# A change to a kernel

A Trainium2 kernel in raw Bass. Each change is traced through the code before it is run; then its result is given, and at the end why.

## The kernel

This version passes the check below. Parts that the changes do not touch are left out, as marked.

~~~python
from contextlib import ExitStack
import concourse.bass as bass
from concourse import mybir
F32 = mybir.dt.float32
F32R = mybir.dt.float32r
I32 = mybir.dt.int32
ALU = mybir.AluOpType
ACT = mybir.ActivationFunctionType
AX = mybir.AxisListType
P = 128
B = 2
ROWS = 1024
H = 256
KT = H // P
T = B * ROWS
C = 16
TOK = H // C
WIN = 8
HD = C // 2
NE = 16
TOP = 6
I = 176
# ... lines 23 to 25 left out
BT = T // NBLK
TILES = BT // P
SHARED = -(-SI // P)
UNITS = SHARED * NBLK
UP = 2 * KT * P
WTILE = UP + H
LN_EPS = 1e-5
COMBO = 3 * HD * P
NT = T * TOP // P + NE - 1
# ... lines 35 to 47 stand in the diff
MARKS = (5, 9, 12, 14, 15, 16)
PARTS = 7
READY = {0: MARKS[0] * TOP, MARKS[0] * TOP - NE + 1: MARKS[1] * TOP, MARKS[1] * TOP - NE + 1: TOK * TOP}
DONE = {first: min(mark * TOP + NE - 1, NT) for first, mark in zip((0,) + MARKS[1:], MARKS[1:])}
C_QKV, C_PROJ, C_GATE = 0, 3 * C, 4 * C
C_ROW = C_GATE + KT * NE
R_BIAS, R_LNW, R_LNB, R_PB, R_CW, R_CB = 0, NE, NE + C, NE + 2 * C, NE + 3 * C, NE + 3 * C + 6 * HD
CONSTS = C_ROW + R_CB + 1
WARM_UP, KEEP_WARM = 22, 10
VISITS = C // 2
# ... lines 58 to 60 left out
QKV_JOBS = B * WIN * 2
# ... lines 62 to 75 left out
XN_OUT_AT = 32
FULL = T * TOP // P
PROJECTIONS_AT = {91 + j: (j,) for j in range(8)}
PROJECTION_WEIGHTS_AT = range(85, 89)
NORM_AT = 100
# ... lines 81 to 96 stand in the diff
    return quota_until(t + 1) - quota_until(t)
def late_jobs(s):
    if s not in range(5):
        return (), (), ()
    n = FIRST_JOBS + 2 * s
# ... lines 102 to 111 left out
    def add(self, k=1):
# ... lines 113 to 115 left out
def build(nc, x, wall, wexp, consts, out):
    ctx = ExitStack()
    with ctx:
        cursor = [16512]
        def at(name, shape, dt=F32, offset=None):
            size = 4
            for n in shape[1:]:
                size *= n
            if offset is None:
                offset = cursor[0]
                cursor[0] += -(-size // 32) * 32
            return nc.alloc_sbuf_tensor_at(name, shape, dt, offset=offset)
        def sem(name):
# ... lines 129 to 135 stand in the diff
        upto_c = at("upto_c", [P, NE, TOK], F32R, prod_at + 1792 * 4)
        sc = at("sc", [P, HD * P])
# ... lines 138 to 150 stand in the diff
        pad_row = at("pad_row", [1, NE], I32)
        blk_at = cursor[0]
        blk_hi = at("blk_hi", [P, 3 * C * WIN], F32R)
        blk_lo = at("blk_lo", [P, 3 * C * WIN], F32R)
        spare = at("spare", [P, WIDE * H], F32, blk_at)
        assert cursor[0] == blk_at + 4 * WIDE * H
        q_at = cursor[0]
        qkv = at("qkv", [P, 2 * B * COMBO])
        after_q, cursor[0] = cursor[0], q_at + 2 * COMBO * 4
        raw_at = cursor[0]
        raw = at("raw", [P, SHARED, WTILE])
        w_lo = at("w_lo", [P, SHARED, WTILE], F32R, raw_at)
# ... lines 163 to 168 stand in the diff
        t_at = cursor[0]
        xT_hi = at("xT_hi", [P, KT, T], F32R)
        xT_lo = at("xT_lo", [P, KT, T], F32R)
        after_t, cursor[0] = cursor[0], t_at
        xg = at("xg", [P, RING, XW])
        assert cursor[0] <= t_at + T * 4
        cursor[0] = t_at + T * 4
        y_s = at("y_s", [P, YRING, H])
        pblk = at("pblk", [P, P])
# ... lines 178 to 190 stand in the diff
        wrec = at("wrec", [P, NE * REC])
        after_w, cursor[0] = cursor[0], wrec_at + TAIL * REC * 4
        sil_at = cursor[0]
# ... lines 194 to 199 stand in the diff
        selm = at("selm", [P, TOK * NE], F32R)
        ediag = at("ediag", [P, P], F32R)
        whole = at("whole", [P, (len(MARKS) + 1) * NE], I32)
        assert cursor[0] <= after_w, cursor[0] - after_w
        cursor[0] = after_w
# ... lines 205 to 209 left out
        x_in = [sem(f"x_in{i}") for i in range(len(XCHUNKS))]
        cst_in, xn_out = sem("cst_in"), sem("xn_out")
        tail_zeros, pads_ok, pad_zeros = sem("tail_zeros"), sem("pads_ok"), sem("pad_zeros")
        xn_in, out_sp, out_act, w_in, tail_in = sem("xn_in"), sem("out_sp"), sem("out_act"), sem("w_in"), sem("tail_in")
        raw_in = [sem(f"raw_in{i}") for i in range(SHARED)]
        sent = [sem(f"sent{i}") for i in range(LANES)]
# ... lines 216 to 221 stand in the diff
        proj_ok, gw_ok, blk_ok, tp, hi_ok, lo_ok = sem("proj_ok"), sem("gw_ok"), sem("blk_ok"), sem("tp"), sem("hi_ok"), sem("lo_ok")
        lt_ps, lt_sb, both_ok, logit_ps, sig_ok = sem("lt_ps"), sem("lt_sb"), sem("both_ok"), sem("logit_ps"), sem("sig_ok")
        qkv_ps, qkv_ok, qkv_odd = sem("qkv_ps"), sem("qkv_ok"), sem("qkv_odd")
        tables, tri_ok, sel_ok, prefix_ps, ediag_ok, erow_ps, rows_ok = (
            sem("tables"), sem("tri_ok"), sem("sel_ok"), sem("prefix_ps"), sem("ediag_ok"), sem("erow_ps"), sem("rows_ok"))
        slots_ok, weights_ok, norm_ok = sem("slots_ok"), sem("weights_ok"), sem("norm_ok")
        wsplit_hi, wsplit_lo = sem("wsplit_hi"), sem("wsplit_lo")
        g_ps, u_ps, sil_ok, m_ok, ihi_ok, ilo_ok, ilo_dve = (
            sem("g_ps"), sem("u_ps"), sem("sil_ok"), sem("m_ok"), sem("ihi_ok"), sem("ilo_ok"), sem("ilo_dve"))
        d_ok, y_ok = sem("d_ok"), sem("y_ok")
        first_ps, second_ps, xt_sb, gate_ok, mid_ok, it_sb, y_sb = (
            sem("first_ps"), sem("second_ps"), sem("xt_sb"), sem("gate_ok"), sem("mid_ok"), sem("it_sb"), sem("y_sb"))
        step, sub_ok, exp_ok, att_ok, attx_ok = sem("step"), sem("sub_ok"), sem("exp_ok"), sem("att_ok"), sem("attx_ok")
        at_ps, at_sb, z_ps, z_sb, sq_ok = sem("at_ps"), sem("at_sb"), sem("z_ps"), sem("z_sb"), sem("sq_ok")
        var_ok, dev_ok = sem("var_ok"), sem("dev_ok")
        row = cst[:, C_ROW:CONSTS]
        begins = sc[:, 0:5 * (PARTS + 1) * NE].rearrange("p (n e) -> p n e", n=5)
        seg = sc[:, HD * P - TOK * NE:]
        begins_left = sc[:, 5 * (PARTS + 1) * NE:HD * P - TOK * NE]
        xw = xrow[:, :].rearrange("p (c w) -> p c w", w=XW)
# ... lines 242 to 244 left out
        SC, VAL, PAIR, GS, GR, BEAT, EIGHT, SUM, ONE, TWO = 0, 256, 512, 896, 960, 1024, 1280, 1408, 1536, 1792
        MORE, SAME, COUNT = 512, 768, 1024
        prodf = prod[:, :, :].rearrange("p a b -> p (a b)")
        def area(a, n):
            return prodf[:, a:a + n]
        def ce(a):
            return area(a, 256).rearrange("p (c e) -> p c e", e=NE)
        def lane_runs():
# ... lines 253 to 259 stand in the diff
            both = sum(m in SHARED_NORMS for m in range(n + 1))
            engine.wait_ge(xn_ok, 2 * (n + 1) - both)
            if n in SHARED_NORMS:
                engine.wait_ge(xn_odd, both)
        def lt_bank(n):
# ... lines 265 to 271 left out
        def qkv_home(bt, i, jh, br):
            c0 = (bt * 2 + br) * COMBO
            home = qkv[:, c0:c0 + COMBO].rearrange("p (t d k) -> p t d k", t=3, d=HD)
            if br == 0:
                return home[:, :, :, i * 16 + jh * 8:i * 16 + jh * 8 + 8]
            return home.rearrange("p t d (j i) -> p i t d j", i=WIN)[:, i, :, :, jh * 8:jh * 8 + 8]
        def rounds(t, later):
            return t + later + 3
        def landed(engine, lanes, n):
            for i, lane in enumerate(lanes):
                if len(range(i, n, LANES)):
                    engine.wait_ge(lane, 16 * len(range(i, n, LANES)))
        def zero_tiles(engine, t0, t1, done):
            engine.dma_start(xs_dram[t0 * P:t1 * P, :].rearrange("(t p) w -> p t w", p=P),
                             zrow[:, :].unsqueeze(1).to_broadcast([P, t1 - t0, XW])).then_inc(done, 16)
# ... lines 287 to 289 left out
        def load_x(engine, n, b_of):
            c0, c1 = XCHUNKS[n]
            for run, b, r in lane_runs():
                if b == b_of:
                    engine.dma_start(yacc[run, c0 * H:c1 * H].rearrange("p (c w) -> p c w", w=H),
                                     x[b].rearrange("(c r) w -> r c w", c=C)[r, c0:c1, :]).then_inc(x_in[n], 16)
        def store_out(engine, i, b, done):
            c0, c1 = OUT_CHUNKS[i]
            engine.wait_ge(norm_ok, (c1 - 1) // TILES + 1)
            engine.wait_ge(added, TOP * sum(first < c1 for first, _ in GROUPS))
            for run, b_of, r in lane_runs():
                if b_of == b:
                    engine.dma_start(out[b].rearrange("(c r) w -> r c w", c=C)[r, c0:c1, :],
                                     yacc[run, c0 * H:c1 * H].rearrange("p (c w) -> p c w", w=H)).then_inc(done, 16)
        block = ctx.enter_context(nc.Block())
        @block.sync
        def _(sp):
            for n in range(len(XCHUNKS)):
                load_x(sp, n, 0)
                if n == 1:
# ... lines 310 to 316 stand in the diff
            sp.wait_ge(pads_ok, 1)
            sp.wait_ge(tail_zeros, 16)
            regs = [sp.alloc_register(f"pad_at{i}") for i in range(4)]
            for e in range(0, NE, 4):
                nc.sync.load(regs, pad_row[0:1, e:e + 4])
                for reg in regs:
                    row0 = nc.sync.snap(reg, min_val=0, max_val=NT * P)
                    sp.dma_start(xs_dram[bass.ds(row0, P), :], zrow[:, :]).then_inc(pad_zeros, 16)
            sp.wait_ge(d_ok, UNITS)
            sp.wait_ge(erow_ps, 1)
            sp.wait_ge(rows_ok, 2)
            sp.wait_ge(weights_ok, 1)
            sp.wait_ge(m_ok, UNITS)
            sp.dma_start(wrec[:, TAIL * REC:], wexp[:, TAIL * REC:]).then_inc(tail_in, 16)
            sp.wait_ge(qkv_ps, QKV_JOBS - WIN)
            def load_tile(t):
                if t in READY:
                    landed(sp, sent, READY[t])
                if t >= RING:
                    sp.wait_ge(mid_ok, t - RING + 1)
                sp.dma_start(xg[:, t % RING, :], xs_dram[t * P:(t + 1) * P, :]).then_inc(xg_in[t % RING], 16)
# ... lines 338 to 350 stand in the diff
                if XN_AT <= t < XN_AT + 2 * 4:
                    sp.wait_ge(attx_ok, 16)
                    sp.wait_ge(xn_out, 16 * 8)
                    run, b, r = lane_runs()[t - XN_AT]
                    sp.dma_start(xn2[run, :], xn_dram[ROWS * b:ROWS * (b + 1), :].rearrange("(k m) w -> k (m w)", m=TOK)[r]
                                 ).then_inc(xn_in, 16)
            for i in range(len(OUT_CHUNKS)):
# ... lines 358 to 370 stand in the diff
            nc.gpsimd.affine_select(out=mask8[:, :], in_=mask8[:, :], compare_op=ALU.is_ge, fill=0.0, base=0,
                                    pattern=[[-C, WIN]], channel_multiplier=1).then_inc(gen, 1)
            pool.wait_ge(gen, 4)
            nc.gpsimd.affine_select(out=mask8[:, :], in_=mask8[:, :], compare_op=ALU.is_ge, fill=0.0, base=C - 1,
                                    pattern=[[C, WIN]], channel_multiplier=-1).then_inc(masks, 1)
            def power(q):
                c0, c1 = XCHUNKS[q]
                pool.wait_ge(stat, q + 1)
                nc.gpsimd.tensor_tensor(rstd[:, c0:c1], mv[:, c0:c1, 1], expo[:, 0:c1 - c0], ALU.pow).then_inc(rstd_ok, 1)
                pool.wait_ge(rstd_ok, q + 1)
                nc.gpsimd.tensor_tensor(mv[:, c0:c1, 0], mv[:, c0:c1, 0], rstd[:, c0:c1], ALU.mult).then_inc(shift_ok, 1)
# ... lines 382 to 391 left out
                                        ).then_inc(ilo_ok, 1)
            nc.gpsimd.memset(prod[:, 1, 0:P], 1.0).then_inc(gen, 1)
            nc.gpsimd.memset(seg[:, :], 1.0).then_inc(gen, 1)
            nc.gpsimd.iota(lane_f[:, :], [[0, 1]], base=0, channel_multiplier=1,
                           allow_small_or_imprecise_dtypes=True).then_inc(tables, 1)
# ... lines 397 to 402 stand in the diff
            split_lo(0)
            for m in range(1, SHARED):
                split_hi(m)
                split_lo(m)
            for u in range(LO_POOL):
# ... lines 408 to 411 left out
            for n in range(TOK * TOP):
                c, k = divmod(n, TOP)
                if n % (4 * TOP) == 0:
                    pool.wait_ge(slots_ok, c // 4 + 1)
                landed_one = n - (FLIGHT_AHEAD if n < PACED else FLIGHT)
                if landed_one >= 0:
                    pool.wait_ge(sent[landed_one % LANES], 16 * (landed_one // LANES + 1))
                if (n - PACED) * 3 // 5 > 0:
                    pool.wait_ge(mid_ok, (n - PACED) * 3 // 5)
                o = c * KEEP + k
# ... lines 422 to 442 stand in the diff
                act.wait_ge(raw_in[m], 16)
                nc.scalar.activation(w_hi[:, m, :], raw[:, m, :], ACT.Copy).then_inc(wsplit_hi, 1)
            def norm(n):
                act.wait_ge(shift_ok, [q for q in range(len(XCHUNKS)) if XCHUNKS[q][0] <= 2 * n][-1] + 1)
                for c in (2 * n,) if n in SHARED_NORMS else (2 * n, 2 * n + 1):
                    nc.scalar.activation(xw[:, c, 0:H], yacc[:, c * H:(c + 1) * H], ACT.Identity, bias=mv[:, c, 0:1],
                                         scale=rstd[:, c:c + 1]).then_inc(xn_ok, 1)
            def high(n):
                act.wait_ge(tp, n + 1)
                nc.scalar.activation(xT_hi[:, :, 2 * n * P:(2 * n + 2) * P].rearrange("p k (c l) -> p c k l", c=2),
                                     bank(n).rearrange("p (c k l) -> p c k l", c=2, k=KT), ACT.Copy).then_inc(hi_ok, 1)
# ... lines 454 to 458 left out
            def qkv_store(n):
                bt, i, jh = job(n)
                act.wait_ge(qkv_ps, n + 1)
                src = job_bank(n)[:, 0:3 * C * WIN].rearrange("p (t r d j) -> p r t d j", t=3, r=2, j=WIN)
# ... lines 463 to 465 left out
            def exponentials(b):
                act.wait_ge(sub_ok, b + 1)
                nc.scalar.activation(sc[:, :], sc[:, :], ACT.Exp, scale=HD ** -0.5).then_inc(exp_ok, 1)
# ... lines 469 to 472 left out
                nc.scalar.activation(sil[:, u % SILS, :], guA[u % 2][:, :], ACT.Silu).then_inc(sil_ok, 1)
            def hi(u):
                if u >= 2:
                    act.wait_ge(d_ok, u - 1)
# ... lines 477 to 483 stand in the diff
            norm(0)
            norm(1)
            high(0)
            for n in range(2, VISITS):
# ... lines 488 to 498 left out
            nc.scalar.activation(area(SC, 256), misc[0][:, 0:TOK * NE], ACT.Sigmoid).then_inc(sig_ok, 1)
            for u in range(UNITS):
                first, second, last = late_jobs(u - 2)
                silu(u)
                for n in range(FIRST_JOBS) if u == 1 else first:
# ... lines 504 to 511 left out
            act.wait_ge(rows_ok, 2)
# ... lines 513 to 520 left out
            def gate(t):
                act.wait_ge(first_ps, t + 1)
                if t >= 2:
                    act.wait_ge(mid_ok, t - 1)
# ... lines 525 to 530 left out
            def result(t):
                if t + 2 in EXP_AT and t:
                    act.wait_ge(y_sb, t)
                act.wait_ge(second_ps, rounds(t, 3))
                if t >= YRING:
                    act.wait_ge(put[t % YRING], 16 * (t // YRING))
                elif t == 0:
                    act.wait_ge(qkv_ps, QKV_JOBS)
                nc.scalar.activation(y_s[:, t % YRING, :], ps_y[:, t % 2 * 2 * H:t % 2 * 2 * H + H], ACT.Copy).then_inc(y_sb, 1)
            def late_step(t):
                for b, piece in ATTX_AT.get(t, ()):
# ... lines 542 to 545 left out
                    act.wait_ge(att_ok, b + 1)
# ... lines 547 to 552 left out
                    some = slice(2 * piece, 2 * piece + 2)
                    nc.scalar.activation(dst[:, some], src[:, some], ACT.Copy).then_inc(attx_ok, 1)
# ... lines 555 to 563 left out
                if t == NORM_AT:
                    act.wait_ge(var_ok, 1)
                    nc.scalar.activation(prod[:, 0, 0:2 * P], mx[:, :, :].rearrange("p h t -> p (h t)"), ACT.Sqrt).then_inc(dev_ok, 1)
# ... lines 567 to 590 left out
        def _(pe):
# ... lines 592 to 622 left out
            def qkv_job(n):
# ... lines 624 to 633 left out
                if n == EARLY_JOBS + 1:
                    pe.wait_ge(rows_ok, 2)
# ... lines 636 to 678 left out
            def down(u):
                tile, b = u % SHARED, u // SHARED
                first, final = tile == 0, tile == SHARED - 1
# ... lines 682 to 730 left out
            def gate_up_tile(t, record):
                pe.wait_ge(xt_sb, t + 1)
                if t >= 2:
                    pe.wait_ge(mid_ok, t - 1)
# ... lines 735 to 738 left out
            def middle(t):
                pe.wait_ge(mid_ok, t + 1)
                if t >= 2:
                    pe.wait_ge(y_sb, t - 1)
# ... lines 743 to 776 left out
            pe.wait_ge(rows_ok, 2)
            sets = [[pe.alloc_register(f"w_of{s}_{i}") for i in range(4)] for s in range(2)]
            held = {}
# ... lines 780 to 786 left out
            for t in range(NT + 3):
                if t < NT:
                    if t % 4 == 0:
                        group = sets[t // 4 % 2]
# ... lines 791 to 800 left out
                if t + 2 < NT:
# ... lines 802 to 808 left out
        def _(dve):
            mine = Tally()
            def do(ins):
                ins.then_inc(step, 1)
                mine.add()
            def settle(but=0):
                dve.wait_ge(step, mine.value() - but)
# ... lines 816 to 818 left out
            def norms(q):
                c0, c1 = XCHUNKS[q]
                dve.wait_ge(x_in[q], 16 * 8)
                for j in range(c0, c1):
                    do(nc.vector.bn_stats(stats[:, j, :], yacc[:, j * H:(j + 1) * H]))
                settle()
                for j in range(c0, c1):
                    do(nc.vector.bn_aggr(mv[:, j, :], stats[:, j, :]))
                settle()
                do(nc.vector.tensor_scalar(mv[:, c0:c1, 0], mv[:, c0:c1, 0], -1.0, None, ALU.mult))
                nc.vector.tensor_scalar_add(mv[:, c0:c1, 1], mv[:, c0:c1, 1], LN_EPS).then_inc(stat, 1)
            def low(n):
                dve.wait_ge(hi_ok, n + 1)
                wide = slice(2 * n * P, (2 * n + 2) * P)
                nc.vector.tensor_tensor(xT_lo[:, :, wide].rearrange("p k (c l) -> p c k l", c=2),
                                        bank(n).rearrange("p (c k l) -> p c k l", c=2, k=KT),
                                        xT_hi[:, :, wide].bitcast(F32).rearrange("p k (c l) -> p c k l", c=2), ALU.subtract
                                        ).then_inc(lo_ok, 1)
            def norm(n):
                dve.wait_ge(shift_ok, [q for q in range(len(XCHUNKS)) if XCHUNKS[q][0] <= 2 * n][-1] + 1)
                c = 2 * n + 1
                nc.vector.tensor_scalar(xw[:, c, 0:H], yacc[:, c * H:(c + 1) * H], rstd[:, c:c + 1], mv[:, c, 0:1], ALU.mult, ALU.add
# ... lines 841 to 844 left out
            def gate_weights():
                dve.wait_ge(cst_in, 16)
                gate = cst[:, C_GATE:C_GATE + KT * NE].rearrange("p (k e) -> p k e", k=KT)
                do(nc.vector.tensor_copy(gw[:, :, 0:NE], gate))
                settle()
                nc.vector.tensor_tensor(gw[:, :, NE:2 * NE], gate, gw[:, :, 0:NE].bitcast(F32), ALU.subtract).then_inc(gw_ok, 1)
            def qkv_weights():
                dve.wait_ge(masks, 2)
                blk = area(PAIR, 3 * C * WIN)
                tt(blk.rearrange("p (c j) -> p c j", j=WIN),
                   cst[:, C_QKV:C_QKV + 3 * C].unsqueeze(2).to_broadcast([P, 3 * C, WIN]),
                   mask8[:, :].unsqueeze(1).to_broadcast([P, 3 * C, WIN]), ALU.mult)
                settle()
                do(nc.vector.tensor_copy(blk_hi[:, :], blk))
                settle()
# ... lines 860 to 866 stand in the diff
                    do(nc.vector.tensor_scalar(mean, mean, 1.0 / C, None, ALU.mult))
                    settle()
                    do(nc.vector.tensor_scalar(part, part, mean, None, ALU.subtract))
                yield
                tt(pblk[:, :].rearrange("p (j c) -> p j c", c=C),
                   cst[:, C_PROJ:C_PROJ + C].unsqueeze(1).to_broadcast([P, WIN, C]),
                   mask8[:, :].unsqueeze(2).to_broadcast([P, WIN, C]), ALU.mult)
                do(nc.vector.tensor_scalar(ones[:, :], ident[0:2, :], 0.0, 1.0, ALU.mult, ALU.add))
                yield
                hi_row, lo_row = (mx[0:2, 1, n * C:(n + 1) * C] for n in range(2))
                do(nc.vector.tensor_copy(prow[:, 0:C], row[0:2, R_PB:R_PB + C]))
                tt(lo_row, row[0:2, R_PB:R_PB + C], prow[:, 0:C].bitcast(F32), ALU.subtract)
                yield
                do(nc.vector.tensor_scalar(hi_row, prow[:, 0:C].bitcast(F32), ident[0:2, 0:1], None, ALU.mult))
                settle()
                do(nc.vector.tensor_scalar(lo_row, lo_row, ident[0:2, 1:2], None, ALU.mult))
                settle()
# ... lines 884 to 890 stand in the diff
            def ranks(values, n, dst):
                beats = area(BEAT, TOK * n * n).rearrange("p (c e f) -> p c e f", c=TOK, e=n)
                for e in range(n):
                    mine_e = values[:, :, e:e + 1]
                    if e:
                        do(nc.vector.tensor_tensor(beats[:, :, e, 0:e], values[:, :, 0:e],
                                                   mine_e.to_broadcast([P, TOK, e]), ALU.is_ge))
                    else:
                        settle()
                    do(nc.vector.tensor_tensor(beats[:, :, e, e:n], values[:, :, e:n],
                                               mine_e.to_broadcast([P, TOK, n - e]), ALU.is_gt))
# ... lines 902 to 905 left out
            def eights(values):
                settle()
                for c in range(TOK):
                    do(nc.vector.max(area(EIGHT + c * KEEP, KEEP), values[:, c, :]))
                    if c % 4 == 3:
                        yield
            def routing():
                dve.wait_ge(tri_ok, 1)
                dve.wait_ge(sig_ok, 1)
                do(nc.vector.tensor_tensor(ce(VAL), ce(SC), row[:, R_BIAS:R_BIAS + NE].unsqueeze(1).to_broadcast([P, TOK, NE]),
                                           ALU.add))
                yield
                v = area(VAL, 256).rearrange("p (n f) -> p n f", f=4)
                pr = area(PAIR, 384).rearrange("p (n s) -> p n s", s=6)
# ... lines 920 to 925 left out
                do(nc.vector.tensor_reduce(area(GS, 64), pr, AX.X, ALU.max))
                yield
                gr = area(GR, 64)
                for _ in ranks(area(GS, 64).rearrange("p (c g) -> p c g", g=4), 4, gr.rearrange("p (c g) -> p c g", g=4)):
# ... lines 930 to 933 left out
                tt(v, v, gr.unsqueeze(2).to_broadcast([P, 64, 4]), ALU.mult)
                yield
                for _ in eights(ce(VAL)):
                    yield
                sixth = area(EIGHT, KEEP * TOK).rearrange("p (c k) -> p c k", k=KEEP)[:, :, TOP - 1:TOP].to_broadcast([P, TOK, NE])
                settle()
                do(nc.vector.tensor_tensor(ce(MORE), ce(VAL), sixth, ALU.is_gt))
                do(nc.vector.tensor_tensor(ce(SAME), ce(VAL), sixth, ALU.is_equal))
                yield
                settle()
                do(nc.vector.tensor_reduce(area(SUM, TOK), ce(MORE), AX.X, ALU.add))
                do(nc.vector.tensor_tensor_scan(area(COUNT, 256), seg[:, :], area(SAME, 256), 0.0, ALU.mult, ALU.add))
                yield
                tt(ce(COUNT), ce(COUNT), area(SUM, TOK).unsqueeze(2).to_broadcast([P, TOK, NE]), ALU.add)
                settle()
                do(nc.vector.scalar_tensor_tensor(area(SAME, 256), area(COUNT, 256), TOP + 0.5, area(SAME, 256), ALU.is_lt, ALU.mult))
                yield
                settle()
                nc.vector.tensor_tensor(selm[:, 0:TOK * NE], area(MORE, 256), area(SAME, 256), ALU.add).then_inc(sel_ok, 1)
                yield
                chosen = selm[:, 0:TOK * NE].bitcast(F32)
                total, comb = area(SUM, TOK), ce(ONE)
                dve.wait_ge(sel_ok, 1)
                by_expert = area(COUNT, 256)
                do(nc.vector.tensor_tensor(by_expert.rearrange("p (e c) -> p c e", c=TOK), ce(MORE), ce(SAME), ALU.add))
                settle()
                nc.vector.tensor_tensor_scan(upto_c[:, :, :].rearrange("p e c -> p (e c)"), seg[:, :], by_expert, 0.0, ALU.mult, ALU.add
# ... lines 961 to 974 stand in the diff
                upto, tiles, begin, shift, work = (begins[:, i, :] for i in range(5))
                every_part = slice(NE, (PARTS + 1) * NE)
                dve.wait_ge(prefix_ps, 1)
                do(nc.vector.tensor_copy(whole[:, 0:2 * NE], counts[:, 0:2 * NE]))
# ... lines 979 to 999 left out
                inner, end, base = (begins_left[0:1, a:b] for a, b in ((0, (PARTS - 1) * NE), ((PARTS - 1) * NE, PARTS * NE),
                                                                      (PARTS * NE, (PARTS + 1) * NE)))
                do(nc.vector.tensor_tensor(inner.rearrange("p (n e) -> p n e", e=NE),
                                           upto[0:1, NE:PARTS * NE].rearrange("p (n e) -> p n e", e=NE),
                                           upto[0:1, PARTS * NE:].unsqueeze(1).to_broadcast([1, PARTS - 1, NE]), ALU.is_lt))
                do(nc.vector.tensor_scalar(base, upto[0:1, PARTS * NE:], 1.0, float(P), ALU.max, ALU.mult))
# ... lines 1006 to 1011 left out
                nc.vector.tensor_tensor(pad_row[:, :], end, base, ALU.add).then_inc(pads_ok, 1)
                yield
                def every(ap, n):
                    return ap[:, n * NE:(n + 1) * NE].unsqueeze(1).to_broadcast([P, TOK, NE])
                dve.wait_ge(weights_ok, 1)
                pos = misc[0][:, 0:TOK * NE].rearrange("p (c e) -> p c e", e=NE)
                beyond = (VAL, MORE, SAME, COUNT, ONE, SC)
                for n, to in enumerate(beyond):
                    do(nc.vector.tensor_tensor(ce(to), pos, every(tiles, n + 1), ALU.is_ge))
                    yield
                do(nc.vector.tensor_tensor(ce(TWO), pos, every(shift, 1), ALU.add))
                yield
                settle(1)
                for n, to in enumerate(beyond):
                    do(nc.vector.tensor_tensor(ce(to), ce(to), every(work, n + 2), ALU.mult))
                    yield
                settle(3)
                do(nc.vector.tensor_tensor(ce(TWO), ce(TWO), ce(beyond[0]), ALU.add))
                do(nc.vector.tensor_tensor(ce(beyond[1]), ce(beyond[1]), ce(beyond[2]), ALU.add))
                yield
                settle(2)
                do(nc.vector.tensor_tensor(ce(beyond[3]), ce(beyond[3]), ce(beyond[4]), ALU.add))
# ... lines 1034 to 1044 left out
                for c in range(TOK):
                    do(nc.vector.max(area(EIGHT + c * KEEP, KEEP), ce(TWO)[:, c, :]))
                    if c % 4 == 3:
                        some = slice((c - 3) * KEEP, (c + 1) * KEEP)
# ... lines 1049 to 1065 left out
            def tile_experts():
                dve.wait_ge(weights_ok, 1)
                dve.wait_ge(erow_ps, 1)
                nc.vector.tensor_scalar(w_row[:, :], misc[0][0:1, 384:384 + RT], float(REC), None, ALU.mult).then_inc(rows_ok, 1)
                nc.vector.tensor_scalar(e_row[:, :], misc[0][0:1, 384:384 + RT], float(H), None, ALU.add).then_inc(rows_ok, 1)
# ... lines 1071 to 1078 left out
            def y_sum(b):
                dve.wait_ge(d_ok, SHARED * (b + 1))
                for j in range(TILES):
                    c = TILES * b + j
                    acc = yacc[:, c * H:(c + 1) * H]
                    last = nc.vector.scalar_tensor_tensor(acc, ps_y[:, j * H:(j + 1) * H], row[:, R_LNB + c:R_LNB + c + 1], acc,
# ... lines 1085 to 1110 left out
            def attention():
                kwq = "p (k w q) -> p k w q"
                for b in range(2 * B):
# ... lines 1114 to 1145 left out
                    nc.vector.tensor_tensor(sk, sk, tm.unsqueeze(1).to_broadcast([P, WIN, P]), ALU.subtract).then_inc(sub_ok, 1)
# ... lines 1147 to 1173 left out
                    for n in range(0, WIN, 2):
# ... lines 1175 to 1183 left out
                        else:
                            nc.vector.tensor_tensor(q, q, prod[:, 1, :], ALU.add).then_inc(att_ok, 1)
                        yield
                    dve.wait_ge(att_ok, b + 1)
            def middle(t, weight):
                dve.wait_ge(gate_ok, t + 1)
                nc.vector.scalar_tensor_tensor(inter_s[:, t % 2, :], guA[t % 2][:, I:2 * I], xg[:, t % RING, bass.ds(weight, 1)],
                                               gate_s[:, t % 2, :], ALU.mult, ALU.mult).then_inc(mid_ok, 1)
# ... lines 1192 to 1200 left out
            def tile_result(t):
                if t:
                    dve.wait_ge(y_sb, t)
                dve.wait_ge(second_ps, rounds(t, 3))
                if t >= YRING:
                    dve.wait_ge(put[t % YRING], 16 * (t // YRING))
                nc.vector.tensor_copy(y_s[:, t % YRING, :], ps_y[:, t % 2 * 2 * H:t % 2 * 2 * H + H]).then_inc(y_sb, 1)
            Zt = Z.rearrange("p (t c) -> p t c", c=C)
            var = mx[:, :, :].rearrange("p h t -> p (h t)")
            dev, newton = prod[:, 0, 0:2 * P], prod[:, 1, 0:2 * P]
            def projected(j):
                dve.wait_ge(sq_ok, j + 1)
                nc.vector.tensor_tensor(Zt[:, 32 * j:32 * j + 32, :], misc[j % 2][:, :].rearrange("p (t c) -> p t c", c=C),
                                        row[:, R_LNW:R_LNW + C].unsqueeze(1).to_broadcast([P, 32, C]), ALU.mult).then_inc(z_sb, 1)
                do(nc.vector.tensor_reduce(var[:, 32 * j:32 * j + 32],
                                           xrow[:, j * 512:(j + 1) * 512].rearrange("p (t c) -> p t c", c=C), AX.X, ALU.add))
            def normalise():
                settle()
                nc.vector.tensor_scalar(var, var, 1.0 / C, LN_EPS, ALU.mult, ALU.add).then_inc(var_ok, 1)
# ... lines 1220 to 1232 left out
                xt = xn2.rearrange("p (t c) -> p t c", c=C)
                for b in range(NBLK):
                    some = slice(TILES * b, TILES * b + TILES)
                    part = Zt[:, :, some]
                    acc = yacc[:, b * 1024:(b + 1) * 1024].rearrange("p (c t) -> p c t", c=TILES)
                    tt(part, part, dev.unsqueeze(2).to_broadcast([P, 2 * P, TILES]), ALU.mult)
                    yield
                    tt(part, part, xt[:, :, some], ALU.add)
                    yield
                    settle()
                    dve.wait_ge(added, sums.value())
                    nc.vector.tensor_tensor(acc, acc, part.rearrange("p t c -> p c t"), ALU.add).then_inc(norm_ok, 1)
                    parts.add()
                    yield
            sums, parts = Tally(), Tally()
# ... lines 1248 to 1259 stand in the diff
            for u in range(-1, UNITS):
                if u >= 0:
                    mult(u)
                for _ in range(ROUTE_PLAN.get(u, 0)):
                    next(route, None)
# ... lines 1265 to 1270 left out
                if u == ROWS_AT + 2:
                    assert next(route, None) is None
                    tile_experts()
                for _ in range(HEADS_PLAN.get(u, 0)):
                    next(heads)
            y_sum(NBLK - 1)
            zeros_left(dve)
            for i in range(EARLY_JOBS // 4):
                qkv_store(EARLY_JOBS + 4 * i + 3)
                next(heads)
            assert AHEAD == sum(HEADS_PLAN.values()) + EARLY_JOBS // 4
# ... lines 1282 to 1284 left out
            sets = [[dve.alloc_register(f"weight_of{s}_{i}") for i in range(4)] for s in range(2)]
            dve.wait_ge(rows_ok, 2)
            for t in range(NT):
                if t % 4 == 0:
                    group = sets[t // 4 % 2]
                    nc.vector.load(group, e_row[0:1, t:t + 4])
                    held = [nc.vector.snap(r, min_val=H, max_val=H + NE - 1) for r in group]
                if t - 1 in EXP_AT and t >= 2:
                    tile_middle(t - 2)
                middle(t, held[t % 4])
# ... lines 1295 to 1298 left out
                for _ in range(attention_quota(t)):
                    next(heads)
                if t in PROJECTION_WEIGHTS_AT:
                    next(weights, None)
                for j in PROJECTIONS_AT.get(t - 1, ()):
                    projected(j)
                for n in ADD_AT.get(t, ()):
                    add_results(n)
                if t >= NORM_AT:
                    next(late)
            assert next(heads, None) is None
            for i, _ in enumerate(late):
                if i % 2:
                    add_results(sums.value())
            for n in range(sums.value(), len(FETCHES)):
                add_results(n)
EXP_AT = {next(t for t in range(1, NT) if quota_until(t - 1) >= sum(WINDOW_OPS[:b]) + 17 - AHEAD): b for b in range(2 * B)}
# ... lines 1316 to 1350 left out
~~~

## The check

Each version is built for the chip and then run in the instruction-level simulator with its race detector on. The run must end, and the outputs must be finite and agree with the reference within bounds. A version can fail by a data race, a semaphore race, a deadlock, NaN or inf, wrong values, a read of memory that it has not written, or a refusal by the build. The simulator fills memory that was never written with NaN and refuses most reads of bytes that still belong to an earlier tile.

## Change 1, to the kernel above

~~~diff
--- before.py
+++ after.py
@@ -35,13 +35,18 @@
 RT = NT + 1
 KEEP = 8
 REC = KT * 2 * I + 2 * H
-XW = H + NE
+XW = H + 2 * NE
+NOWHERE = 1e6
 RING = 7
 LEAD = 4
 LANES = 6
-FLIGHT_AHEAD, FLIGHT = 3, 3
-PACED = 40
+FLIGHT_AHEAD, FLIGHT = 2, 3
+PACED = 36
 YRING = 4
+HOME_FROM = 38
+YBACK = 6
+IDS = 8
+DIRECT = NT - YRING
 WINDOW_OPS = (41, 41, 41, 41)
 AHEAD = 11
 SENT_BY = 32
@@ -81,16 +86,16 @@
 GROUPS = ((0, 3), (3, 6), (6, 9), (9, 12), (12, 14), (14, 15), (15, 16))
 WIDE = 3
 FETCHES = tuple((first, last, k) for first, last in GROUPS for k in range(TOP))
-FEW, PLACES = 4, 7
+PLACES = 5
 ADD_AT = {}
-for _n in range(24):
-    ADD_AT.setdefault(76 + 14 * _n // 9, []).append(_n)
-def place_of(n):
-    return n % FEW if n < 2 * FEW else n % PLACES
-def before_at(n):
-    return next((m for m in range(n - 1, -1, -1) if place_of(m) == place_of(n)), None)
-def fetched(n):
-    return sum(last - first for first, last, _ in (FETCHES[m] for m in range(n + 1) if place_of(m) == place_of(n)))
+for _n in range(30):
+    ADD_AT.setdefault(87 + _n if _n < 18 else 105 + (_n - 18) // 2 if _n < 24 else 109 + (_n - 24) // 3, []).append(_n)
+def home_at(s):
+    return HOME_FROM + 2 * s // 3
+def back_at(s):
+    return max(home_at(s), s + 4)
+def read_at(n):
+    return next((t for t, some in ADD_AT.items() if n in some), NT + 3)
 def quota_until(t):
     return min(sum(WINDOW_OPS) - AHEAD, 7 * min(t, SENT_BY) // 4 + (19 * max(t - SENT_BY, 0) + 9) // 10)
 def attention_quota(t):
@@ -129,7 +134,8 @@
             return ctx.enter_context(nc.semaphore(name))
         xn_dram = nc.dram_tensor("xn_dram", [T, H], F32).ap()
         xs_dram = nc.dram_tensor("xs_dram", [(NT + 1) * P, XW], F32).ap()
-        y_dram = nc.dram_tensor("y_dram", [NT * P, H], F32).ap()
+        y_dram = nc.dram_tensor("y_dram", [DIRECT * P, H], F32).ap()
+        y_home = nc.dram_tensor("y_home", [T * TOP, H], F32).ap()
         yacc = at("yacc", [P, TOK * H])
         prod_at = cursor[0]
         prod = at("prod", [P, 2, HD * P])
@@ -138,13 +144,7 @@
         cst = at("cst", [P, CONSTS])
         ident = at("ident", [P, P])
         mask8 = at("mask8", [P, WIN])
-        stats = at("stats", [P, TOK, 6])
-        mv = at("mv", [P, TOK, 2])
-        rstd = at("rstd", [P, TOK])
-        expo = at("expo", [P, 8])
-        idle = at("idle", [P, 1])
-        gw = at("gw", [P, KT, 2 * NE], F32R)
-        lane_f = at("lane_f", [P, 1])
+        home_i = at("home_i", [P, LANES], I32)
         slot_i = at("slot_i", [P, KEEP * TOK], I32)
         w_row = at("w_row", [1, RT], I32)
         e_row = at("e_row", [1, RT], I32)
@@ -163,6 +163,13 @@
         w_hi = at("w_hi", [P, SHARED, WTILE], F32R)
         in_hi = at("in_hi", [P, 2, BT], F32R)
         zrow = at("zrow", [P, XW])
+        lane_f = at("lane_f", [P, 1])
+        stats = at("stats", [P, TOK, 6])
+        mv = at("mv", [P, TOK, 2])
+        rstd = at("rstd", [P, TOK])
+        expo = at("expo", [P, 8])
+        idle = at("idle", [P, 1])
+        first_f = at("first_f", [P, TOK])
         assert cursor[0] <= after_q, cursor[0] - after_q
         cursor[0] = after_q
         xrow = at("xrow", [P, C * XW])
@@ -178,13 +185,15 @@
         prow = at("prow", [2, P], F32R)
         ones = at("ones", [2, P], F32R)
         mx = at("mx", [P, 2, P])
+        ids = at("ids", [P, 2, IDS, NE])
         assert cursor[0] <= t_at + 2 * T * 4
         cursor[0] = t_at + 2 * T * 4
         xgT = at("xgT", [P, 2, KT * P])
         gate_s = at("gate_s", [P, 2, I])
         inter_s = at("inter_s", [P, 2, I])
         interT = at("interT", [HALF, 2, 2 * P])
-        gat = at("gat", [P, FEW - 1, WIDE * H])
+        y_back = at("y_back", [P, YBACK, H])
+        gat = at("gat", [P, WIDE * H])
         assert cursor[0] <= after_t, cursor[0] - after_t
         cursor[0] = after_t
         wrec_at = cursor[0]
@@ -194,6 +203,7 @@
         sil = at("sil", [P, SILS, BT])
         in_lo = at("in_lo", [P, SILS, BT], F32R, sil_at)
         lt = at("lt", [2 * NE, LTS, 2 * P], F32, sil_at)
+        gw = at("gw", [P, KT, 2 * NE], F32R)
         both = at("both", [2 * NE, NE])
         tri = at("tri", [P, P], F32R)
         all1 = at("all1", [P, P], F32R)
@@ -216,6 +226,9 @@
         xg_in = [sem(f"xg_in{i}") for i in range(RING)]
         put = [sem(f"put{i}") for i in range(YRING)]
         got = [sem(f"got{i}") for i in range(PLACES)]
+        back = [sem(f"back{i}") for i in range(YBACK)]
+        home = [sem(f"home{i}") for i in range(LANES)]
+        ids_in, home_ok = [sem(f"ids_in{i}") for i in range(2)], sem("home_ok")
         added = sem("added")
         masks, zeros, gen, stat = sem("masks"), sem("zeros"), sem("gen"), sem("stat")
         rstd_ok, shift_ok, xn_ok, xn_odd = sem("rstd_ok"), sem("shift_ok"), sem("xn_ok"), sem("xn_odd")
@@ -253,7 +266,7 @@
             return [(slice(32 * a + b, 32 * a + 32, 2), b, slice(a, 64, 4)) for a in range(4) for b in range(B)]
         def by_lane(table, b, r):
             return table[ROWS * b:ROWS * (b + 1), :].rearrange("(c r) w -> r c w", c=C)[r]
-        places = [gat[:, i, :] for i in range(FEW - 1)] + [spare[:, :], sc[:, 0:WIDE * H]] + [prod[:, i, H:H + WIDE * H] for i in range(2)]
+        places = [gat[:, :], spare[:, :], sc[:, 0:WIDE * H]] + [prod[:, i, H:H + WIDE * H] for i in range(2)]
         def bank(n):
             return (misc[1][:, :], ps_y[:, 0:2 * H], ps_y[:, 2 * H:4 * H])[n % 3]
         def normed(engine, n):
@@ -310,7 +323,7 @@
                     sp.dma_start(cst[:, :], consts).then_inc(cst_in, 16)
             for m in range(SHARED):
                 sp.dma_start(raw[:, m, :], wall[m]).then_inc(raw_in[m], 16)
-            sp.wait_ge(zeros, 1)
+            sp.wait_ge(zeros, 2)
             zero_tiles(sp, FULL, NT + 1, tail_zeros)
             for e in range(TAIL):
                 sp.dma_start(wrec[:, e * REC:(e + 1) * REC], wexp[:, e * REC:(e + 1) * REC]).then_inc(w_in, 16)
@@ -338,13 +351,47 @@
             def store_tile(t):
                 sp.wait_ge(y_sb, t + 1)
                 sp.dma_start(y_dram[t * P:(t + 1) * P, :], y_s[:, t % YRING, :]).then_inc(put[t % YRING], 16)
+            def load_ids(g):
+                if g == 0:
+                    landed(sp, sent, TOK * TOP)
+                elif g >= 2:
+                    sp.wait_ge(home_ok, IDS * (g - 1))
+                n = min(IDS, NT - IDS * g)
+                sp.dma_start(ids[:, g % 2, 0:n, :],
+                             xs_dram[IDS * g * P:(IDS * g + n) * P, H + NE:XW].rearrange("(t p) e -> p t e", p=P)
+                             ).then_inc(ids_in[g % 2], 16)
+            def load_back(s):
+                sp.wait_ge(put[s % YRING], 16 * (s // YRING + 1))
+                if s >= YBACK:
+                    sp.wait_ge(home[(s - YBACK) % LANES], 16 * ((s - YBACK) // LANES + 1))
+                sp.dma_start(y_back[:, s % YBACK, :], y_dram[s * P:(s + 1) * P, :]).then_inc(back[s % YBACK], 16)
+            by_token = y_home.rearrange("(c p k) w -> p c k w", p=P, k=TOP)
+            def load_results(n):
+                first, last, k = FETCHES[n]
+                landed(sp, home, DONE[max(d for d in DONE if d <= first)])
+                if n >= PLACES:
+                    sp.wait_ge(added, n - PLACES + 1)
+                else:
+                    sp.wait_ge(att_ok, 2 * B)
+                sp.dma_start(places[n % PLACES][:, 0:(last - first) * H].rearrange("p (c w) -> p c w", w=H), by_token[:, first:last, k, :]
+                             ).then_inc(got[n % PLACES], 16)
             for t in range(LEAD):
                 load_tile(t)
-            for t in range(NT + 3):
+            sent_back = read = read_ids = 0
+            for t in range(NT + 4):
                 if t + LEAD < NT:
                     load_tile(t + LEAD)
-                if t >= 3:
+                if 3 <= t < DIRECT + 3:
                     store_tile(t - 3)
+                while IDS * read_ids < NT and home_at(IDS * read_ids) - 2 <= t:
+                    load_ids(read_ids)
+                    read_ids += 1
+                while sent_back < DIRECT and back_at(sent_back) <= t:
+                    load_back(sent_back)
+                    sent_back += 1
+                while read < len(FETCHES) and read_at(read) <= t:
+                    load_results(read)
+                    read += 1
                 if t - XN_OUT_AT in range(2 * 4):
                     run, b, r = lane_runs()[t - XN_OUT_AT]
                     sp.dma_start(by_lane(xn_dram, b, r), xw[run, :, 0:H]).then_inc(xn_out, 16)
@@ -358,13 +405,14 @@
                 store_out(sp, i, 0, out_sp)
             sp.wait_ge(out_sp, 16 * 4 * len(OUT_CHUNKS))
             for i in range(YRING):
-                sp.wait_ge(put[i], 16 * len(range(i, NT, YRING)))
+                sp.wait_ge(put[i], 16 * len(range(i, DIRECT, YRING)))
         @block.gpsimd
         def _(pool):
             nc.gpsimd.memset(ident[:, :], 0.0).then_inc(gen, 1)
             nc.gpsimd.memset(mask8[:, :], 1.0).then_inc(gen, 1)
             nc.gpsimd.memset(expo[:, :], -0.5).then_inc(gen, 1)
-            nc.gpsimd.memset(zrow[:, :], 0.0).then_inc(zeros, 1)
+            nc.gpsimd.memset(zrow[:, 0:H + NE], 0.0).then_inc(zeros, 1)
+            nc.gpsimd.memset(zrow[:, H + NE:XW], NOWHERE).then_inc(zeros, 1)
             pool.wait_ge(gen, 3)
             nc.gpsimd.affine_select(out=ident[:, :], in_=ident[:, :], compare_op=ALU.not_equal, fill=1.0, base=0,
                                     pattern=[[-1, P]], channel_multiplier=1).then_inc(masks, 1)
@@ -397,6 +445,8 @@
             pool.wait_ge(gen, 6)
             nc.gpsimd.affine_select(out=prod[:, 1, P:2 * P], in_=prod[:, 1, 0:P], compare_op=ALU.is_ge, fill=0.0, base=-1,
                                     pattern=[[1, P]], channel_multiplier=-1).then_inc(tables, 1)
+            nc.gpsimd.iota(first_f[:, :], [[P * TOP, TOK]], base=-1, channel_multiplier=TOP,
+                           allow_small_or_imprecise_dtypes=True).then_inc(tables, 1)
             nc.gpsimd.memset(seg[:, :].rearrange("p (c e) -> p c e", e=NE)[:, :, 0:1], 0.0).then_inc(tables, 1)
             for q in range(len(XCHUNKS)):
                 power(q)
@@ -422,21 +472,28 @@
                 nc.gpsimd.indirect_dma_start(xs_dram[0:DONE[max(d for d in DONE if d <= c)] * P, :],
                                              bass.IndirectOffsetOnAxis(slot_i[:, o:o + 1], 0), xw[:, c, :], None
                                              ).then_inc(sent[n % LANES], 16)
-            def stored(c):
-                for i in range(YRING):
-                    pool.wait_ge(put[i], 16 * len(range(i, DONE[c], YRING)))
-            for n, (first, last, k) in enumerate(FETCHES):
-                if k == 0 and first in DONE:
-                    stored(first)
-                if before_at(n) is not None:
-                    pool.wait_ge(added, before_at(n) + 1)
-                elif n >= FEW:
-                    pool.wait_ge(att_ok, 2 * B)
-                for c in range(first, last):
-                    o, there = c * KEEP + k, (c - first) * H
-                    nc.gpsimd.indirect_dma_start(places[place_of(n)][:, there:there + H], None,
-                                                 y_dram[0:DONE[max(d for d in DONE if d <= first)] * P, :],
-                                                 bass.IndirectOffsetOnAxis(slot_i[:, o:o + 1], 0)).then_inc(got[place_of(n)], 16)
+            sets = [[pool.alloc_register(f"id_of{s}_{i}") for i in range(4)] for s in range(2)]
+            pool.wait_ge(rows_ok, 2)
+            for s in range(NT):
+                if s % 4 == 0:
+                    group = sets[s // 4 % 2]
+                    nc.gpsimd.load(group, e_row[0:1, s:s + 4])
+                    held = [nc.gpsimd.snap(r, min_val=H, max_val=H + NE - 1) for r in group]
+                pool.wait_ge(mid_ok, min(home_at(s), NT))
+                pool.wait_ge(ids_in[s // IDS % 2], 16 * (s // IDS // 2 + 1))
+                if s >= LANES:
+                    pool.wait_ge(home[s % LANES], 16 * (s // LANES))
+                nc.gpsimd.tensor_copy(home_i[:, s % LANES:s % LANES + 1], ids[:, s // IDS % 2, s % IDS, bass.ds(held[s % 4] - H, 1)]
+                                      ).then_inc(home_ok, 1)
+                if s < DIRECT:
+                    pool.wait_ge(back[s % YBACK], 16 * (s // YBACK + 1))
+                    rows = y_back[:, s % YBACK, :]
+                else:
+                    pool.wait_ge(y_sb, s + 1)
+                    rows = y_s[:, s % YRING, :]
+                pool.wait_ge(home_ok, s + 1)
+                nc.gpsimd.indirect_dma_start(y_home[:, :], bass.IndirectOffsetOnAxis(home_i[:, s % LANES:s % LANES + 1], 0), rows, None,
+                                             bounds_check=T * TOP - 1, oob_is_err=False).then_inc(home[s % LANES], 16)
         @block.scalar
         def _(act):
             def split_hi(m):
@@ -477,7 +534,7 @@
                 act.wait_ge(m_ok, u + 1)
                 nc.scalar.activation(in_hi[:, u % 2, :], sil[:, u % SILS, :], ACT.Copy).then_inc(ihi_ok, 1)
             load_x(act, 0, 1)
-            act.wait_ge(zeros, 1)
+            act.wait_ge(zeros, 2)
             nc.scalar.activation(idle[:, :], zrow[:, 0:1], ACT.Sigmoid)
             for n in range(1, len(XCHUNKS)):
                 load_x(act, n, 1)
@@ -860,7 +917,7 @@
                 nc.vector.tensor_tensor(blk_lo[:, :], blk, blk_hi[:, :].bitcast(F32), ALU.subtract).then_inc(blk_ok, 1)
             def projection_weights():
                 for a, part in enumerate((cst[:, C_PROJ:C_PROJ + C], row[:, R_PB:R_PB + C])):
-                    mean = stats[:, 0, a:a + 1]
+                    mean = mx[:, 1, 2 * C + a:2 * C + a + 1]
                     settle()
                     do(nc.vector.tensor_reduce(mean, part, AX.X, ALU.add))
                     settle()
@@ -884,7 +941,7 @@
                 nc.vector.tensor_tensor(prow[:, :].rearrange("p (j c) -> p j c", c=C), hi_row.unsqueeze(1).to_broadcast([2, WIN, C]),
                                         lo_row.unsqueeze(1).to_broadcast([2, WIN, C]), ALU.add).then_inc(proj_ok, 1)
             def dispatch_constants():
-                dve.wait_ge(tables, 3)
+                dve.wait_ge(tables, 4)
                 do(nc.vector.tensor_copy(all1[:, :], prod[:, 1, 0:P]))
                 do(nc.vector.tensor_copy(begins[:, 0, 0:NE], zrow[:, 0:NE]))
                 nc.vector.tensor_copy(tri[:, :], prod[:, 1, P:2 * P]).then_inc(tri_ok, 1)
@@ -961,14 +1018,17 @@
                                              ).then_inc(sel_ok, 1)
                 yield
                 do(nc.vector.tensor_tensor(comb, chosen.rearrange("p (c e) -> p c e", e=NE), ce(SC), ALU.mult))
-                settle()
+                do(nc.vector.tensor_tensor_scan(area(VAL, 256), seg[:, :], chosen, 0.0, ALU.mult, ALU.add))
+                settle(1)
                 do(nc.vector.tensor_reduce(total, comb, AX.X, ALU.add))
-                settle()
+                settle(1)
+                do(nc.vector.tensor_tensor(xw[:, :, H + NE:XW], ce(VAL), first_f[:, :].unsqueeze(2).to_broadcast([P, TOK, NE]), ALU.add))
+                settle(1)
                 do(nc.vector.tensor_scalar_add(total, total, 1e-20))
                 settle()
                 do(nc.vector.reciprocal(total, total))
                 settle()
-                nc.vector.scalar_tensor_tensor(xw[:, :, H:XW], comb, 2.5, total.unsqueeze(2).to_broadcast([P, TOK, NE]), ALU.mult,
+                nc.vector.scalar_tensor_tensor(xw[:, :, H:H + NE], comb, 2.5, total.unsqueeze(2).to_broadcast([P, TOK, NE]), ALU.mult,
                                                ALU.mult).then_inc(weights_ok, 1)
                 yield
                 counts = misc[0][:, TOK * NE:(TOK + len(MARKS)) * NE]
@@ -1248,12 +1308,12 @@
             def add_results(n):
                 first, last, _ = FETCHES[n]
                 acc = yacc[:, first * H:last * H]
-                dve.wait_ge(got[place_of(n)], 16 * fetched(n))
+                dve.wait_ge(got[n % PLACES], 16 * (n // PLACES + 1))
                 if sums.value():
                     dve.wait_ge(added, sums.value())
                 if parts.value():
                     dve.wait_ge(norm_ok, parts.value())
-                nc.vector.tensor_tensor(acc, acc, places[place_of(n)][:, 0:(last - first) * H], ALU.add).then_inc(added, 1)
+                nc.vector.tensor_tensor(acc, acc, places[n % PLACES][:, 0:(last - first) * H], ALU.add).then_inc(added, 1)
                 sums.add()
             route = routing()
             heads = attention()
~~~

### Trace

1. Hunks, in order.
   - Constants: XW goes 272 to 288. NOWHERE, HOME_FROM, YBACK=6, IDS=8 and DIRECT=NT-YRING are new. PACED is 36 and FLIGHT_AHEAD is 2.
   - Schedule: PLACES=5, a new ADD_AT, and home_at, back_at and read_at.
   - DRAM: y_dram shrinks and y_home is new.
   - SBUF: stats, mv, rstd, expo, idle and lane_f move under the second half of qkv, with first_f. gw moves into the wrec tail. ids, y_back, home_i and one gat are placed.
   - Semaphores: back, home, ids_in and home_ok.
   - SP: load_ids, load_back and load_results. Pool: zrow in two memsets, an iota, and a scatter loop in place of the gathers. ACT waits zeros 2.
   - DVE: mean moves to mx, tables 4, the id scan, and the new got counts.

2. Numbers. NT = 2048*6/128+15 = 111, so DIRECT = 107 and RT = 112. DONE = {0:69, 9:87, 12:99, 14:105, 15:111}. FETCHES has 42 entries.

3. Does the total SBUF fit? In bytes: 16512 start, yacc 16384, prod 8192, sc 4096, cst 864, ident 512, mask8 32, home_i 32, slot_i 512, w_row 448, e_row 448, pad_row 64, blk pair 3072, qkv 49152, xrow 18432, the xT pair 32768, wrec 16*1216*4 = 77824. The sum is 229344, against 224 KiB = 229376. It fits, provided the left-out lines 205 to 209 add no SBUF.

4. Overlays.
   - xg is 7*1152 = 8064, within 8192.
   - y_s 4096, pblk, prow and ones 1536, mx 1024 and ids 1024 make 7680, within 8192.
   - xgT 2048, gate_s 1408, inter_s 1408, interT 2048, y_back 6144 and gat 3072 make 16128, within 16384.
   - Under qkv, SI is not printed. NBLK=4 follows from `yacc[:, b * 1024:...]`. If SHARED is 3, raw and w_hi take 18432, in_hi 4096, zrow 1152 and the moved small ones 736: 24416, within 24576.
   - The wrec tail gains 256 bytes; TAIL and SILS are hidden, so that total cannot be formed.

5. Are moved bytes read after qkv's second half is stored? first_f is read before weights_ok. ACT's printed `act.wait_ge(rows_ok, 2)` follows the whole route, because tile_experts runs after `assert next(route, None) is None`. The late reader of stats, projection_weights, now uses mx columns 32 and 33, disjoint from hi_row and lo_row at 0..31. Later uses of idle, if any, are in left-out lines. The gate matmuls, which read gw, feed the selection that erow_ps and rows_ok come after, and SP waits for both before loading the tail.

6. Are the ids right? seg is 0 at e=0, so the scan over chosen restarts per token and gives 1..6 at the chosen experts. first_f = 768c+6p-1. The sum is (128c+p)*6+k, matching `"(c p k) w -> p c k w"` as written for by_token. Its maximum is 12287, exact in fp32. Each of the 12288 rows is named once, so load_results meets no unwritten row.

7. Do the relaxed settles hold? After comb and the scan, `settle(1)` covers comb, which the reduce reads. The next `settle(1)` covers the scan, which the id add reads. The next covers the reduce, before total is changed. A full settle follows, so xw's id columns are written before weights_ok rises. VAL was last read by the MORE and SAME compares, settled long before. first_f is covered by `tables, 4`: lane iota, affine_select, new iota, seg memset make exactly four.

8. Padding rows. The two memsets raise zeros to 2, and both printed waits ask for 2. Padding rows carry 1e6, converted to int32 1000000, above `bounds_check=T * TOP - 1` with oob_is_err False, so they are dropped. A real row holds its own expert's id in the column picked by `held[s % 4] - H`, since e_row carries H plus the expert.

9. Can dispatch stall? load_tile(39) runs at SP t=35 and needs 96 scatters. The last, n=95, waits mid_ok 59*3//5 = 35, that is tiles 0..34, while tiles to 38 are loaded. load_tile(15) needs 54 scatters; n=53 waits mid_ok 10, with tiles to 14 loaded. Neither closes a cycle. y_s is no block either: tiles to 31 are stored, so results to 35 may be written.

10. ids ring. load_ids(0) runs at t=36, after all 96. Group g>=2 waits home_ok 8(g-1), exactly the copies of groups up to g-2, and targets the same half. For g=13 at t=105, home_ok 96 needs copy 95 (mid_ok 101) and load_back up to 94, issued at t=100. Its n is 7, ending at tile 110.

11. y_back ring. s=0 and 1 go at t=38, s=6 at t=42 after home[0] reaches 16. That scatter needs mid_ok 38 and back[0], both earlier. s=106 goes at t=110 and waits for scatter 100, paced at mid_ok 104. Could put[0]>=16 be met by tile 4's store? Result 4 itself waits put[0]>=16 before writing y_s, so stores on one semaphore are serial. back and home are serial likewise: load s+6 waits scatter s, and scatter s waits back s.

12. Direct tiles 107..110. Result 107 waits put[3] at 26*16, the stores 3..103; result 110 waits put[2] at 27*16, the stores to 106. No later result takes those slots. Pool waits `y_sb, s + 1`, then home_ok for its index column. home_i is reused only after home[s%6] at 16*(s//6). SP's end counts use DIRECT and match 27, 27, 27, 26.

13. Readback. At t=87 load_results(0) needs 69 scatters: s=68 is paced at mid_ok 83, with load_back at t=83. DVE reached mid_ok 88 before its add at 87. SP at 87 first waits y_sb 85, which by `rounds(t, 3)` belongs to PE's same round; the round's inner lines are hidden, but tiles to 90 are already loaded. n=18 at 105 needs s=86 (pace 95). n=24 at 109 needs s=98 (pace 103), and added 20. n=30..41 go at t=114, and n=36 needs all 111, with mid_ok capped at NT. No cycle appears.

14. Places. Reload n waits added n-4, so add n-5 is finished on the same place; got[n%5] then counts 16*(n//5+1). Fetches n<5 wait att_ok 4, covering sc and prod; dev and newton use prod columns 0..255, while the places start at 256. Concurrent later scatters write rows of other tokens, since tokens below a mark have all their slots below DONE.

15. Is the whole-tensor destination `y_home[:, :]` a reported race with these reads? The dispatch already scatters with a declared range from row 0 while load_tile(0) reads after 30 scatters, so actual rows appear to be what counts. The Trainium skill does not say how the simulator treats it. GPSIMD issues indirect DMAs, and all operands are in SBUF or DRAM, which is legal for it. The Trainium skill, on DMA, asks for a wait on the full completion count before a dependent DMA; put, back and home are all waited that way.

16. Weighing. No certain fault was found. The tightest item is space. The riskiest access is SP's read of y_home, closed by `landed(sp, home, DONE[...])`. Left over are a race reported on the broad scatter and late users of moved buffers in hidden lines. The forecast is a pass.

Verdict before the run: it passes the check (chance of passing: 82 in 100).

### Result

The version passed the check. It also gave the right result on a Trainium2 chip.

## Why change 1 passed

A near version failed with a data race:

~~~text
RaceCondition: Single-core race (core 0)
WRITE(qkv_64) without proper synchronization with prior op READ(stats_71) which is DVE instruction #484, but this WRITE is only synchronized with DVE instructions through #481. The current op is SDMA packets on HWDGE queue of SP (qSPDynamicHW) engines 0,1,2,3,4,5,6,7,8,9,10,11,12,13,14,15 (#319 on engine 0).
[cut]
~~~

From that version to this one:

~~~diff
--- before.py
+++ after.py
@@ -918,5 +918,5 @@
             def projection_weights():
                 for a, part in enumerate((cst[:, C_PROJ:C_PROJ + C], row[:, R_PB:R_PB + C])):
-                    mean = stats[:, 0, a:a + 1]
+                    mean = mx[:, 1, 2 * C + a:2 * C + a + 1]
                     settle()
                     do(nc.vector.tensor_reduce(mean, part, AX.X, ALU.add))
~~~

The riskiest edit moves `stats` out of its own bytes into the overlay under the second half of `qkv`. It has a late reader: `projection_weights` kept its `mean` there.

The near version's message names exactly this pair. An SP queue DMA, WRITE(qkv_64), is ordered only with DVE through #481, while READ(stats_71) is DVE #484. The write is likely `sp.dma_start(xn2[run, :], ...)`, if `xn2` is a view of `qkv`; that definition is left out. The waits printed directly before it are `attx_ok` 16 and `xn_out` 128. Neither counts the `step` increments of `projection_weights`, and by the message SP's earlier waits reach DVE only through #481, so the DMA may overwrite `mean` before DVE has read it.

`mean = mx[:, 1, 2 * C + a:2 * C + a + 1]` removes the shared bytes. `mx` lies in the xT area, outside `qkv`. Columns 32 and 33 miss `hi_row` and `lo_row`, which hold 0 to 31. The next printed writer of those columns is `projected(5)`, on DVE at t = 97, after the four generator steps at 85 to 88 and their `settle()` calls.

The kernel before the change kept `stats` outside `qkv`, so the same lines were safe there. The deciding rule comes from the message: a write needs ordering after every earlier read of the same bytes. The near version on a chip: not run.

The trace in hindsight. The forecast was right. Step 5 decided it, by noting that "The late reader of stats, projection_weights, now uses mx columns 32 and 33". It did not name the SP DMA into `qkv` that makes the old place unsafe, nor show that its waits miss those reads. Step 16 ranked the `y_home` read as riskiest instead. Steps 3, 4, 5 and 13 rested partly on left-out lines, and step 15 guessed how the simulator treats the broad scatter. The result settles for the simulator that no race is reported on that scatter, that the space fits, and that no hidden reader of the moved buffers fails.

To carry over. When a buffer is moved onto bytes that a later DMA reuses, list every reader of it, scratch uses in late helper code included, and check that the DMA's waits cover the last of them.
